# A change to a kernel

A Trainium2 kernel in raw Bass. Each change is traced through the code before it is run; then its result is given, and at the end why.

## The inputs

From the reference program:

~~~python
kernel_name = 'mk_macaron_d1_jaxref_r4_95fe4b'
~~~

The reference program's inputs, by name, type and shape:

~~~text
L0_attn_x: float32 [8, 1024, 256]
L0_attn_ln_g: float32 [256]
L0_attn_ln_b: float32 [256]
L0_attn_Wq: float32 [256, 256]
L0_attn_bq: float32 [256]
L0_attn_Wk: float32 [256, 256]
L0_attn_bk: float32 [256]
L0_attn_Wv: float32 [256, 256]
L0_attn_bv: float32 [256]
L0_attn_Wp: float32 [256, 256]
L0_attn_Wo: float32 [256, 256]
L0_attn_bo: float32 [256]
L0_attn_u_bias: float32 [16, 16]
L0_attn_v_bias: float32 [16, 16]
L0_ffn_weight: float32 [256, 256]
L0_ffn_aux_weight1: float32 [256, 256]
L0_ffn_aux_weight2: float32 [256, 256]
L0_ffn_bias: float32 [256]
~~~

## The kernel

This version passes the check below. Parts that the changes do not touch are left out, as marked.

~~~python
from contextlib import ExitStack
import concourse.bass as bass
from concourse import mybir
F32 = mybir.dt.float32
ALU = mybir.AluOpType
ACT = mybir.ActivationFunctionType
P = 128
B, S, D, H = 8, 1024, 256, 16
DH = D // H
C = D // P
EPS = 1e-5
SCALE = DH ** -0.5
STRIP = 32
GAPS = 4
HALF = S // 2
TILES = S // P
UNITS = H * B
NT = UNITS * TILES
BODY = 2 * TILES
LEAD = 8
READ_LAG = 4
RING = 8
PITCH = S + 1
QUAD = 4
VW = 32
GROUP = 4
ROWS = GROUP * P
# ... lines 28 to 34 stand in the diff
def broadcast_groups(row, n=GROUP):
    return row.unsqueeze(1).to_broadcast([P, n, D])
def row_stats(eng, src, stats):
    for t in range(GROUP):
        ins = eng.bn_stats(stats[:, t, :], src[:, t, :])
    return ins
def row_moments(eng, stats, moments):
    for t in range(GROUP):
        ins = eng.bn_aggr(moments[:, t, :], stats[:, t, :])
    return ins
def normal_rows(eng, src, moments, scale, out):
    for t in range(GROUP):
        ins = eng.tensor_scalar(out[:, t, :], src[:, t, :], moments[:, t, 0:1], scale[:, t:t + 1],
                                ALU.subtract, ALU.mult)
    return ins
def turn_rows(eng, bank0, src, ident):
    for c in range(C):
        for t in range(GROUP):
            ins = eng.transpose(bank0[:, c, t * P:(t + 1) * P], src(t, c), ident[:, :])
    return ins
def rows_times(eng, banks, xT, w):
    for t in range(GROUP):
        for c in range(C):
            ins = eng.matmul(banks[:, t // 2, (t % 2) * D:(t % 2 + 1) * D],
                             xT[:, c, t * P:(t + 1) * P], w[:, c, :], start=(c == 0), stop=(c == C - 1))
    return ins
def front_phase(nc, keep, a):
    with ExitStack() as ctx:
        def sb(name, shape, dt=F32):
            return ctx.enter_context(nc.sbuf_tensor("fr_" + name, shape, dt))
        def ring(n, name, shape, dt=F32):
            return [sb(f"{name}{k}", shape, dt) for k in range(n)]
        def sem(name):
# ... lines 68 to 74 stand in the diff
        ln_b_rep = sb("ln_b_rep", [P, C, P])
        cols = sb("cols", [P, 6, C])
        bv_row = sb("bv_row", [P, D])
# ... lines 78 to 88 stand in the diff
        x1, x1_bo, z1, z2, act_in = (ring(2, n, [P, GROUP, D]) for n in ("x1", "x1_bo", "z1", "z2", "act_in"))
        z1T, z2T = ring(2, "z1T", [P, C, ROWS]), ring(2, "z2T", [P, C, ROWS])
        (stats1, moments1, variance1, scale1), (stats2, moments2, variance2, scale2) = (
            (ring(2, f"stats{n}_", [P, GROUP, 6]), ring(2, f"moments{n}_", [P, GROUP, 2]),
             ring(2, f"variance{n}_", [P, GROUP]), ring(2, f"scale{n}_", [P, GROUP])) for n in (1, 2))
        qk = ring(2, "qk", [P, 3, C, ROWS])
        values = ring(2, "values", [P, H * P])
        ps_a, ps_b = (ctx.enter_context(nc.psum_tensor(f"fr_ps_{n}", [P, 2, 512], F32)) for n in ("a", "b"))
        ps_qk = ctx.enter_context(nc.psum_tensor("fr_ps_qk", [P, 4, 512], F32))
        x_in, x1_out, qk_out, v_out = sems(X_RING, "x_in"), sems(2, "x1_out"), sems(2, "qk_out"), sems(2, "v_out")
        stats1_ready, moments1_ready, variance1_ready, scale1_ready, z1_ready = (
            sem(n + "1_ready") for n in ("stats", "moments", "variance", "scale", "z"))
        stats2_ready, moments2_ready, variance2_ready, scale2_ready, z2_ready = (
            sem(n + "2_ready") for n in ("stats", "moments", "variance", "scale", "z"))
        (turned1, zT1, ffn, biased, tanhed, x1_ready, x1_bo_ready, turned2, zT2, qk_mm, q_copied, k_copied,
         v_mm, v_copied) = (
            sem(n) for n in ("turned1", "zT1", "ffn", "biased", "tanhed", "x1_ready", "x1_bo_ready", "turned2",
# ... lines 106 to 112 stand in the diff
        def chunks(w):
# ... lines 114 to 119 stand in the diff
            def load(g):
                sp.dma_start(x[g % X_RING][:, :, :], rows[:, g, :, :]).then_inc(x_in[g % X_RING], 16)
            load(0)
# ... lines 123 to 129 stand in the diff
            load(4)
            sp.wait_ge(zeroed, 1)
            with nc.allow_non_contiguous_dma(reason="the zero column"):
                sp.dma_start(a["scores"].rearrange("n (t p c) -> p (n t) c", p=P, c=PITCH)[:, :, 0], zeros[:, :])\
                    .then_inc(score_zero, 16)
# ... lines 135 to 141 stand in the diff
                    sp.dma_start(value_rows[b], values[b % 2][:, :].rearrange("p (h n) -> p h n", n=P))\
# ... lines 143 to 153 stand in the diff
                    if real(g + 2 + X_RING):
# ... lines 155 to 164 stand in the diff
            def turn_weights():
                pe.wait_ge(ffn_in, 16 * 4)
                for k, w in enumerate((w_ffn, aux1)):
                    for c in range(C):
                        for r in range(C):
                            ins = pe.transpose(ps_qk[:, k, c * D + r * P:c * D + (r + 1) * P],
                                               w[:, r, c * P:(c + 1) * P], keep["ident"][:, :])
                ins.then_inc(w_turned, 1)
            def second_third():
                pe.wait_ge(w_copied, 1)
                for r in range(C):
                    for k in range(C):
                        ins = pe.matmul(ps_qk[:, 2, r * D:(r + 1) * D], turned_w[:, 1, k, r * P:(r + 1) * P],
# ... lines 178 to 185 stand in the diff
                for i, w in enumerate(("wq", "wk")):
                    for c in range(C):
                        for k in range(C):
                            ins = pe.matmul(ps_b[:, 1, 2 * i + c:2 * i + c + 1], keep[w][:, k, c * P:(c + 1) * P],
                                            cols[:, LN_B, k:k + 1], start=(k == 0), stop=(k == C - 1))
                ins.then_inc(bias_mm, 1)
            def whole_ffn():
                pe.wait_ge(aux_copied, 1)
                for r in range(C):
                    for k in range(C):
                        ins = pe.matmul(ps_qk[:, 3, r * D:(r + 1) * D], turned_w[:, 0, k, r * P:(r + 1) * P],
# ... lines 197 to 203 stand in the diff
                        for k in range(C):
                            ins = pe.matmul(ps_qk[:, 2 * c + n, :], w_pos[:, k, c * P:(c + 1) * P],
                                            pe_T[:, k, n * 512:(n + 1) * 512], start=(k == 0), stop=(k == C - 1))
                ins.then_inc(pos_mm, 1)
            turn_weights()
            biases()
            second_third()
            for g in steps:
                if g == -2:
                    whole_ffn()
                    pe.wait_ge(w3_copied, 1)
                    pe.wait_ge(bq_k_ready, 1)
# ... lines 216 to 230 left out
                if real(g - 1):
# ... lines 232 to 235 left out
                    rows_times(pe, ps_a, z2T[(g - 1) % 2], keep["wv"]).then_inc(v_mm, 1)
# ... lines 237 to 246 left out
                if real(g):
# ... lines 248 to 251 left out
                    else:
                        pe.wait_ge(q_copied, g)
                        pe.wait_ge(k_copied, g)
                    for i, w in enumerate(("wq", "wk")):
                        for f in range(C):
                            for kk in range(C):
                                ins = pe.matmul(ps_qk[:, 2 * i + f, :], keep[w][:, kk, f * P:(f + 1) * P],
                                                z2T[g % 2][:, kk, :], start=(kk == 0), stop=(kk == C - 1))
                    ins.then_inc(qk_mm, 1)
        @block.scalar
# ... lines 262 to 276 stand in the diff
            act.wait_ge(aux_mm, 1)
            act.activation(aux12[:, :, :].rearrange("p c n -> p (c n)"), ps_qk[:, 2, :], ACT.Copy).then_inc(aux_copied, 1)
            for g in steps:
                if g == -2:
# ... lines 281 to 286 stand in the diff
                        act.wait_ge(ffn, g + 2)
                    act.activation(z1T[(g + 3) % 2][:, :, :], ps_a[:, :, :], ACT.Copy).then_inc(zT1, 1)
                if real(g - 1):
# ... lines 290 to 296 stand in the diff
                                qk[k][:, o, f, :].rearrange("p (t u g) -> p t g u", u=P // GAPS, g=GAPS),
                                ps_qk[:, f, :].rearrange("p (t g u) -> p t g u", u=P // GAPS, g=GAPS),
                                ACT.Identity, bias=keep["b_qk"][:, o, f:f + 1])
                    ins.then_inc(q_copied, 1)
                if real(g + 2):
                    act.wait_ge(biased, g + 3)
                    act.activation(act_in[g % 2][:, :, :], act_in[g % 2][:, :, :], ACT.Tanh).then_inc(tanhed, 1)
                if g == -1:
                    act.wait_ge(pos_mm, 1)
                    act.activation(pos[:, :, :].rearrange("p c m -> p (c m)"),
                                   ps_qk[:, :, :].rearrange("p b m -> p (b m)"), ACT.Copy).then_inc(pos_copied, 1)
                if real(g + 1):
                    act.wait_ge(turned2, g + 2)
                    if real(g - 1):
                        act.wait_ge(v_mm, g)
                    act.activation(z2T[(g + 1) % 2][:, :, :], ps_b[:, :, :], ACT.Copy).then_inc(zT2, 1)
        @block.vector
        def _(dve):
            def copy_keys(g):
# ... lines 316 to 322 stand in the diff
                ins.then_inc(k_copied, 1)
            def statistics1(g):
                dve.wait_ge(x_in[g % X_RING], 16 * (g // X_RING + 1))
                row_stats(dve, x[g % X_RING], stats1[g % 2]).then_inc(stats1_ready, 1)
                at_once(dve, stats1_ready, g + 1)
# ... lines 328 to 336 left out
            def add_bias(g):
                dve.wait_ge(ffn, g + 1)
                dve.tensor_tensor(act_in[g % 2][:, :, :], ps_b[:, :, :].rearrange("p a (t d) -> p (a t) d", d=D),
                                  broadcast_groups(keep["b_ffn"][:, :]), ALU.add).then_inc(biased, 1)
# ... lines 341 to 346 left out
            def copy_values(g):
# ... lines 348 to 351 left out
                dst = values[b % 2][:, :].rearrange("p (h t d) -> p t h d", h=H, d=DH)
# ... lines 353 to 364 left out
            def add_bo(g):
                if g > 1:
                    dve.wait_ge(x1_out[g % 2], 16 * (g // 2))
                dve.tensor_tensor(x1_bo[g % 2][:, :, :], x1[g % 2][:, :, :], broadcast_groups(keep["bo"][:, :]),
# ... lines 369 to 371 left out
                if real(g - 2):
                    dve.wait_ge(turned2, g - 1)
                normal_rows(dve, x1[g % 2], moments2[g % 2], scale2[g % 2], z2[g % 2]).then_inc(z2_ready, 1)
            def spread_ln_b():
                dve.wait_ge(bias_in, 16 * BIAS_LOADS)
# ... lines 377 to 384 stand in the diff
                dve.wait_ge(bq_k_ready, 1)
                dve.tensor_tensor(keep["b_qk"][:, 0, :], bq_k[:, 0, :], cols[:, U, :], ALU.add)
                dve.tensor_tensor(keep["b_qk"][:, 1, :], bq_k[:, 0, :], cols[:, V, :], ALU.add)
                dve.tensor_copy(keep["b_qk"][:, 2, :], bq_k[:, 1, :])
                for w in ("wq", "wk", "wv"):
                    for c in range(C):
                        ins = dve.tensor_scalar(keep[w][:, c, :], keep[w][:, c, :], cols[:, LN_G, c:c + 1], None,
                                                ALU.mult)
                ins.then_inc(qkv_scaled, 1)
            dve.memset(keep["minus_half"][:, :], -0.5).then_inc(halved, 1)
            dve.memset(zeros[:, :], 0.0).then_inc(zeroed, 1)
            for g in steps:
# ... lines 397 to 410 left out
                if real(g - 1):
                    copy_values(g - 1)
                if real(g + 2):
                    statistics2(g + 2)
                    add_bo(g + 2)
# ... lines 416 to 422 stand in the diff
                    pool.tensor_tensor(scale1[g % 2][:, :], variance1[g % 2][:, :], keep["minus_half"][:, :], ALU.pow)\
                        .then_inc(scale1_ready, 1)
                if real(g + 2):
                    pool.wait_ge(variance2_ready, g + 3)
                    pool.tensor_tensor(scale2[g % 2][:, :], variance2[g % 2][:, :], keep["minus_half"][:, :], ALU.pow)\
                        .then_inc(scale2_ready, 1)
def attention_phase(nc, keep, a):
    with ExitStack() as ctx:
        def sb(name, shape, dt=F32):
            return ctx.enter_context(nc.sbuf_tensor("at_" + name, shape, dt))
        def psum(name, shape):
            return ctx.enter_context(nc.psum_tensor("at_" + name, shape, F32))
        def sem(name):
            return ctx.enter_context(nc.semaphore("at_" + name))
        def sems(name, n):
            return [sem(f"{name}{k}") for k in range(n)]
        pos_out = sb("pos_out", [P, RING, S])
        pos_in = sb("pos_in", [P, RING, S])
        neg_max = sb("neg_max", [P, RING])
        prob = [sb(f"prob{k}", [P, TILES, QUAD * P]) for k in range(2)]
        left = [sb(f"left{k}", [P, S]) for k in range(2)]
        right = [sb(f"right{k}", [P, HALF]) for k in range(2)]
        v_in = [sb(f"v_in{k}", [P, P]) for k in range(2)]
        v_aug = [sb(f"v_aug{k}", [P, TILES, VW]) for k in range(2)]
        head_T = sb("head_T", [P, QUAD * P])
        inverse = sb("inverse", [P, QUAD])
        head = [sb(f"head{k}", [P, TILES * DH]) for k in range(2)]
# ... lines 450 to 456 stand in the diff
                             "pv_mm", "pv_copied", "head_mm", "inverted", "normed", "v_ready", "cleared", "blanked"))
        class Tile:
            def __init__(self, r, t):
                self.r, self.t = r, t
                self.unit_in_body, self.i = t // TILES, t % TILES
                self.slot, self.side = t % RING, self.unit_in_body % 2
            def count(self, each=1, add=0):
                return self.r * (BODY * each) + (self.t * each + add)
            def rounds(self, n, add=0):
                return self.r * (16 * BODY // n) + 16 * (self.t // n + add)
            def units(self, each=1, add=0):
                return self.r * (2 * each) + (self.unit_in_body * each + add)
            def quads(self, add=0):
# ... lines 470 to 480 stand in the diff
                step(0, t)
            with eng.Fori(1, last) as r:
                for t in range(BODY):
                    step(r, t)
            for t in range(BODY + 8):
                step(last, t)
        score_dram = a["scores"]
# ... lines 488 to 522 stand in the diff
                if t.past(RING):
                    at_once(sp, turned, t.count(2, 2 - 2 * RING))
                src = score_dram[t.side, (t.i * P + 1) * S:(t.i * P + 1 + P) * S]
                sp.dma_start(pos_in[:, t.slot, :], src.rearrange("(g u c) -> u g c", g=GAPS, c=S))\
# ... lines 527 to 553 stand in the diff
                    read_back(Tile(0, w - READ_LAG))
            rounds(sp, step)
            for k in range(2):
# ... lines 557 to 576 stand in the diff
                pe.wait_ge(shifted, t.count(1, 1))
                for n in range(2):
                    if t.past(1):
                        pe.wait_ge(exped, t.count(2, n - 1))
                    for j in range(4):
                        kt = 4 * n + j
                        ins = pe.transpose(ps_turn[:, n, j * P:(j + 1) * P],
                                           pos_in[:, t.slot, kt * P:(kt + 1) * P], keep["ident"][:, :])
                    ins.then_inc(turned, 1)
            def times_values(t, half):
                if half == 0:
                    pe.wait_ge(v_ready, t.units(1, 1))
                    pe.wait_ge(exped, t.count(2, 2 * QUAD))
                    if t.past(QUAD):
                        pe.wait_ge(pv_copied, t.quads())
                for g in range(4):
                    kt = 4 * half + g
                    ins = pe.matmul(ps_pv[VW * g:VW * (g + 1), :], v_aug[t.side][:, kt, :],
                                    prob[t.t // QUAD % 2][:, kt, :], start=(half == 0), stop=(half == 1))
                if half == 1:
                    ins.then_inc(pv_mm, 1)
            def fold(t):
                pe.wait_ge(pv_copied, t.quads(1))
                if t.past(QUAD):
                    pe.wait_ge(normed, t.quads())
                for k in range(QUAD):
                    ins = pe.matmul(ps_head[:, k, 0:VW], head_T[:, k * P:(k + 1) * P], keep["fold"][:, :],
                                    start=True, stop=True)
                ins.then_inc(head_mm, 1)
            def step(r, t):
                if Tile(r, t).real():
                    content_room(Tile(r, t))
# ... lines 609 to 617 stand in the diff
                    times_values(Tile(r, t - 6), 1)
                if t % QUAD == 0 and Tile(r, t - 8).real():
                    fold(Tile(r, t - 8))
# ... lines 621 to 629 stand in the diff
            def copy_positional(t):
                act.wait_ge(pos_mm, t.count(1, 1))
                if t.past(RING):
                    act.wait_ge(written[t.slot], t.rounds(RING))
                act.activation(pos_out[:, t.slot, :], ps_pos[:, :, :].rearrange("p a m -> p (a m)"), ACT.Copy)\
                    .then_inc(pos_copied, 1)
            def exponentials(t):
                if t.i % QUAD == 0 and t.past(2 * QUAD):
                    act.wait_ge(pv_mm, t.quads(-1))
                for n in range(2):
                    act.wait_ge(turned, t.count(2, n + 1))
# ... lines 641 to 653 left out
        def _(dve):
            def total(t):
                dve.wait_ge(con_mm, t.count(1, 1))
                dve.wait_ge(read[t.slot], t.rounds(RING, 1))
                if t.past(RING):
                    dve.wait_ge(shifted, t.count(1, 1 - RING))
                dve.nop(nofuse=True)
                dve.tensor_tensor_reduce(pos_in[:, t.slot, :], ps_con[:, :, :].rearrange("p a m -> p (a m)"),
                                         pos_in[:, t.slot, :], -SCALE, 3.0e38, ALU.add, ALU.min,
                                         neg_max[:, t.slot:t.slot + 1]).then_inc(scored, 1)
# ... lines 664 to 668 left out
            def normalise(t):
# ... lines 670 to 672 left out
                dve.reciprocal(inverse[:, :], ps_head[:, :, DH]).then_inc(inverted, 1)
                dve.wait_ge(inverted, t.quads(1))
                if t.i == 0 and t.past(BODY):
                    dve.wait_ge(head_out[t.side], t.r * 16 + 16 * (t.unit_in_body // 2))
# ... lines 677 to 687 left out
            rounds(dve, step)
        @block.gpsimd
        def _(pool):
            def less_maximum(t):
                at_once(pool, scored, t.count(1, 1))
                pool.tensor_scalar(pos_in[:, t.slot, :], pos_in[:, t.slot, :], -1.0, neg_max[:, t.slot:t.slot + 1],
                                   ALU.mult, ALU.add).then_inc(shifted, 1)
            def copy_values(t):
                pool.wait_ge(vals_in[t.side], t.r * 16 + 16 * (t.unit_in_body // 2 + 1))
                if t.past(BODY):
                    pool.wait_ge(pv_mm, t.units(2, -2))
# ... lines 699 to 713 stand in the diff
            ins.then_inc(cleared, 1)
            rounds(pool, step)
def closing_phase(nc, keep, a):
    with ExitStack() as ctx:
        def ring(n, name, shape, dt=F32):
            return [ctx.enter_context(nc.sbuf_tensor(f"cl_{name}{k}", shape, dt)) for k in range(n)]
        def sem(name):
            return ctx.enter_context(nc.semaphore("cl_" + name))
        def sems(n, name):
            return [sem(f"{name}{k}") for k in range(n)]
        heads = ring(HEAD_RING, "heads", [P, H, P])
        x1_bo, x2 = ring(X1_RING, "x1_bo", [P, GROUP, D]), ring(X2_RING, "x2", [P, GROUP, D])
        z, act_in, out, by_row = (ring(2, n, [P, GROUP, D]) for n in ("z", "act_in", "out", "by_row"))
        head_T, zT = ring(2, "head_T", [P, C, ROWS]), ring(2, "zT", [P, C, ROWS])
        stats, moments = ring(2, "stats", [P, GROUP, 6]), ring(2, "moments", [P, GROUP, 2])
        scale, variance = ring(2, "scale", [P, GROUP]), ring(2, "variance", [P, GROUP])
        ps_head, ps_proj, ps_z, ps_ffn = (ctx.enter_context(nc.psum_tensor("cl_ps_" + n, [P, 2, 512], F32))
                                          for n in ("head", "proj", "z", "ffn"))
        heads_in, x1_in, out_done = sems(HEAD_RING, "heads_in"), sems(X1_RING, "x1_in"), sems(2, "out_done")
        stats_ready, moments_ready, variance_ready, scale_ready, z_ready = (
            sem(n + "_ready") for n in ("stats", "moments", "variance", "scale", "z"))
        regrouped, turned1, headT, proj, x2_ready, turned2, zT_ready, ffn, biased, tanhed, out_ready = (
            sem(n) for n in ("regrouped", "turned1", "headT", "proj", "x2_ready", "turned2", "zT_ready", "ffn", "biased",
# ... lines 737 to 743 stand in the diff
        steps = range(-4, GROUPS + 2)
        @block.sync
        def _(sp):
            def load_heads(b):
                sp.dma_start(heads[b % HEAD_RING][:, :, :], head_rows[b]).then_inc(heads_in[b % HEAD_RING], 16)
# ... lines 749 to 764 left out
            for k in range(2):
                sp.wait_ge(out_done[k], 16 * GROUPS // 2)
        @block.tensor
        def _(pe):
            for g in steps:
# ... lines 770 to 781 left out
                if real(g + 2):
# ... lines 783 to 785 left out
                    rows_times(pe, ps_proj, head_T[g % 2], keep["wo"]).then_inc(proj, 1)
# ... lines 787 to 792 left out
        def _(act):
            for g in steps:
                if real(g + 3):
# ... lines 796 to 798 left out
                    act.activation(head_T[(g + 3) % 2][:, :, :], ps_head[:, :, :], ACT.Copy).then_inc(headT, 1)
# ... lines 800 to 802 left out
                if real(g):
# ... lines 804 to 806 left out
                    act.activation(zT[g % 2][:, :, :], ps_z[:, :, :], ACT.Copy).then_inc(zT_ready, 1)
                if real(g + 4):
# ... lines 809 to 813 left out
                    act.activation(by_row[k][:, :, :].rearrange("p t (h d) -> p t h d", d=DH),
                                   heads[b % HEAD_RING][:, :, k * w:(k + 1) * w].rearrange("p h (t d) -> p t h d", d=DH),
                                   ACT.Copy).then_inc(regrouped, 1)
        @block.vector
        def _(dve):
            def add_bias(g):
# ... lines 820 to 822 left out
                dve.tensor_tensor(act_in[g % 2][:, :, :], ps_ffn[:, :, :].rearrange("p a (t d) -> p (a t) d", d=D),
                                  broadcast_groups(keep["b_ffn"][:, :]), ALU.add).then_inc(biased, 1)
# ... lines 825 to 863 left out
        def _(pool):
            for g in range(GROUPS):
                pool.wait_ge(variance_ready, g + 1)
                pool.tensor_tensor(scale[g % 2][:, :], variance[g % 2][:, :], keep["minus_half"][:, :], ALU.pow)\
                    .then_inc(scale_ready, 1)
def macaron_layer(nc, a):
# ... lines 870 to 877 stand in the diff
    with ExitStack() as ctx:
        def sb(name, shape, dt=F32):
            return ctx.enter_context(nc.sbuf_tensor("keep_" + name, shape, dt))
        keep = {n: sb(n, [P, C, D]) for n in ("wq", "wk", "wv", "wo", "w3")}
        keep |= {n: sb(n, [P, D]) for n in ("b_ffn", "bo", "bv")}
# ... lines 883 to 888 stand in the diff
        closing_phase(nc, keep, a)
_INS = ['L0_attn_x', 'L0_attn_ln_g', 'L0_attn_ln_b', 'L0_attn_Wq', 'L0_attn_bq', 'L0_attn_Wk', 'L0_attn_bk',
        'L0_attn_Wv', 'L0_attn_bv', 'L0_attn_Wp', 'L0_attn_Wo', 'L0_attn_bo', 'L0_attn_u_bias', 'L0_attn_v_bias',
        'L0_ffn_weight', 'L0_ffn_aux_weight1', 'L0_ffn_aux_weight2', 'L0_ffn_bias']
def constants():
    import math
    import numpy as np
    pos = np.arange(S, dtype=np.float32)[:, None]
    div = np.exp(np.arange(0, D, 2, dtype=np.float32) * np.float32(-math.log(10000.0) / D))
    ang = pos * div
    pe = np.stack([np.sin(ang), np.cos(ang)], axis=-1).reshape(S, D)
    return {"pe_T": np.ascontiguousarray(pe.T, dtype=np.float32), "ident": np.eye(P, dtype=np.float32),
            "fold": np.tile(np.eye(VW, dtype=np.float32), (P // VW, 1))}
# ... lines 902 to 916 left out
~~~

## The check

Each version is built for the chip and then run in the instruction-level simulator with its race detector on. The run must end, and the outputs must be finite and agree with the reference within bounds. A version can fail by a data race, a semaphore race, a deadlock, NaN or inf, wrong values, a read of memory that it has not written, or a refusal by the build. The simulator fills memory that was never written with NaN and refuses most reads of bytes that still belong to an earlier tile.

## Change 1, to the kernel above

~~~diff
--- before.py
+++ after.py
@@ -28,7 +28,8 @@
 GROUPS = B * S // ROWS
 HEAD_RING, X1_RING, X2_RING = 3, 4, 5
 X_RING = 5
-BIAS_LOADS = 14
+BIAS_LOADS, VECTOR_LOADS = 4, 14
+QK_STORES = 5 * C
 def at_once(eng, sem, value):
     eng.wait_ge(sem, value)
     eng.nop(nofuse=True)
@@ -68,7 +69,8 @@
             return ctx.enter_context(nc.semaphore("fr_" + name))
         def sems(n, name):
             return [sem(f"{name}{k}") for k in range(n)]
-        w_ffn, aux1, aux2, w_pos = (sb(n, [P, C, D]) for n in ("w_ffn", "aux1", "aux2", "w_pos"))
+        w_ffn, aux1, aux2 = (sb(n, [P, C, D]) for n in ("w_ffn", "aux1", "aux2"))
+        wq_rows, wk_rows, wp_rows, w_pos = (sb(n, [P, C, D]) for n in ("wq_rows", "wk_rows", "wp_rows", "w_pos"))
         pe_T = sb("pe_T", [P, C, S])
         turned_w = sb("turned_w", [P, 2, C, D])
         aux12 = sb("aux12", [P, C, D])
@@ -78,11 +80,11 @@
         bq_k = sb("bq_k", [P, 2, C])
         pos = sb("pos", [P, C, S])
         zeros = sb("zeros", [P, 2 * TILES])
-        ffn_in, bias_in, pos_w_in, score_zero, pos_out = (
-            sem(n) for n in ("ffn_in", "bias_in", "pos_w_in", "score_zero", "pos_out"))
-        (w_turned, w_copied, aux_mm, aux_copied, w3_mm, w3_copied, zeroed, halved, ln_b_spread, bias_mm, bq_k_ready,
+        ffn_in, bias_in, vectors_in, pos_w_in, score_zero, pos_out, pos_keys_in = (
+            sem(n) for n in ("ffn_in", "bias_in", "vectors_in", "pos_w_in", "score_zero", "pos_out", "pos_keys_in"))
+        (qk_dealt, pos_dealt, pos_blank, w_turned, w_copied, aux_mm, aux_copied, w3_mm, w3_copied, zeroed, halved, ln_b_spread, bias_mm, bq_k_ready,
          qkv_scaled, pos_mm, pos_copied) = (
-            sem(n) for n in ("w_turned", "w_copied", "aux_mm", "aux_copied", "w3_mm", "w3_copied", "zeroed", "halved",
+            sem(n) for n in ("qk_dealt", "pos_dealt", "pos_blank", "w_turned", "w_copied", "aux_mm", "aux_copied", "w3_mm", "w3_copied", "zeroed", "halved",
                              "ln_b_spread", "bias_mm", "bq_k_ready", "qkv_scaled", "pos_mm", "pos_copied"))
         LN_G, LN_B, BQ, BK, U, V = range(6)
         x = ring(X_RING, "x", [P, GROUP, D])
@@ -106,7 +108,7 @@
                              "zT2", "qk_mm", "q_copied", "k_copied", "v_mm", "v_copied"))
         rows = a["L0_attn_x"].rearrange("b (g t p) d -> p (b g) t d", p=P, t=GROUP)
         x1_rows = a["x1"].rearrange("(g t p) d -> p g t d", p=P, t=GROUP)
-        value_rows = a["values"].rearrange("(h b) p n -> b p h n", b=B)
+        value_rows = a["values"].rearrange("(b h) p n -> b p h n", b=B)
         block = ctx.enter_context(nc.Block())
         def real(g):
             return 0 <= g < GROUPS
@@ -114,6 +116,8 @@
             return w.rearrange("(c p) n -> p c n", p=P)
         def by_feature(v):
             return v.rearrange("(c p) -> p c", p=P)
+        def dealt(w):
+            return w.rearrange("p (h c d) -> p c h d", c=C, d=DH // C)
         steps = range(-4, GROUPS + 1)
         @block.sync
         def _(sp):
@@ -123,7 +127,7 @@
             for dst, src in ((w_ffn, "L0_ffn_weight"), (aux1, "L0_ffn_aux_weight1"), (aux2, "L0_ffn_aux_weight2")):
                 sp.dma_start(dst[:, :, :], chunks(a[src])).then_inc(ffn_in, 16)
             load(1)
-            sp.dma_start(w_pos[:, :, :], chunks(a["L0_attn_Wp"])).then_inc(pos_w_in, 16)
+            sp.dma_start(wp_rows[:, :, :], chunks(a["L0_attn_Wp"])).then_inc(pos_w_in, 16)
             sp.dma_start(pe_T[:, :, :], chunks(a["pe_T"])).then_inc(pos_w_in, 16)
             load(2)
             load(3)
@@ -135,7 +139,17 @@
             for g in steps:
                 if g == 0:
                     sp.wait_ge(pos_copied, 1)
-                    sp.dma_start(a["pos_rows"].rearrange("(c p) m -> p c m", p=P), pos[:, :, :]).then_inc(pos_out, 16)
+                    for c in range(C):
+                        sp.dma_start(a["pos_rows"][:, c * DH // C:(c + 1) * DH // C, :], pos[:, c, :])\
+                            .then_inc(pos_out, 16)
+                if g == 3:
+                    sp.wait_ge(pos_out, 16 * C)
+                    sp.wait_ge(pos_blank, 1)
+                    for n in range(2):
+                        first = (2 + n) * STRIP
+                        sp.dma_start(keep["pos_keys"][first:first + STRIP:2, :].rearrange("d (h m) -> d h m", h=H),
+                                     a["pos_rows"].rearrange("h d m -> d h m")[:, :, n * HALF:(n + 1) * HALF])\
+                            .then_inc(pos_keys_in, 16)
                 if real(g - 1) and g % 2 == 0:
                     b = (g - 1) // 2
                     sp.wait_ge(v_copied, g)
@@ -143,11 +157,18 @@
                         .then_inc(v_out[b % 2], 16)
                 if real(g - 1):
                     b, k = (g - 1) // 2, (g - 1) % 2
-                    for o, copied in ((2, k_copied), (0, q_copied), (1, q_copied)):
-                        sp.wait_ge(copied, g)
-                        dst = a["qk_rows"][o, b, :, k * ROWS:(k + 1) * ROWS]
-                        sp.dma_start(dst.rearrange("(c p) s -> p c s", p=P), qk[k][:, o, :, :])\
+                    half = DH // C
+                    sp.wait_ge(k_copied, g)
+                    for c in range(C):
+                        sp.dma_start(a["keys"][b * H:(b + 1) * H, k, c * half:(c + 1) * half, :], qk[k][:, 2, c, :])\
                             .then_inc(qk_out[k], 16)
+                    sp.wait_ge(q_copied, g)
+                    for o, slot in ((0, b * H + 1), (1, b * H)):
+                        for c in range(C):
+                            for strip in (2 * o, 2 * o + 1):
+                                sp.dma_start(a["queries"][slot:slot + H, strip, c * half:(c + 1) * half,
+                                                          k * ROWS:(k + 1) * ROWS], qk[k][:, o, c, :])\
+                                    .then_inc(qk_out[k], 16)
                 if real(g + 2):
                     sp.wait_ge(x1_bo_ready, g + 3)
                     sp.dma_start(x1_rows[:, g + 2, :, :], x1_bo[g % 2][:, :, :]).then_inc(x1_out[g % 2], 16)
@@ -155,10 +176,10 @@
                         sp.wait_ge(x1_ready, g + 3)
                         load(g + 2 + X_RING)
             sp.wait_ge(score_zero, 16)
-            sp.wait_ge(pos_out, 16)
+            sp.wait_ge(pos_keys_in, 32)
             for k in range(2):
                 sp.wait_ge(x1_out[k], 16 * GROUPS // 2)
-                sp.wait_ge(qk_out[k], 16 * 3 * GROUPS // 2)
+                sp.wait_ge(qk_out[k], 16 * QK_STORES * GROUPS // 2)
                 sp.wait_ge(v_out[k], 16 * B // 2)
         @block.tensor
         def _(pe):
@@ -178,8 +199,8 @@
                                         aux2[:, k, :], start=(k == 0), stop=(k == C - 1))
                 ins.then_inc(aux_mm, 1)
             def biases():
-                pe.wait_ge(bias_in, 16 * BIAS_LOADS)
                 pe.wait_ge(ln_b_spread, 1)
+                pe.wait_ge(qk_dealt, 1)
                 for k in range(C):
                     pe.matmul(ps_b[:, 0, 0:D], ln_b_rep[:, k, :], keep["wv"][:, k, :], start=(k == 0),
                               stop=(k == C - 1))
@@ -197,7 +218,7 @@
                                         aux12[:, k, :], start=(k == 0), stop=(k == C - 1))
                 ins.then_inc(w3_mm, 1)
             def positions():
-                pe.wait_ge(pos_w_in, 32)
+                pe.wait_ge(pos_dealt, 1)
                 pe.wait_ge(w3_copied, 1)
                 for c in range(C):
                     for n in range(2):
@@ -262,15 +283,21 @@
         def _(act):
             act.dma_start(keep["ident"][:, :], a["ident"]).then_inc(ffn_in, 16)
             with nc.allow_non_contiguous_dma(reason="vectors of 256 by feature"):
-                for k, v in ((LN_B, a["L0_attn_ln_b"]), (LN_G, a["L0_attn_ln_g"]), (BQ, a["L0_attn_bq"]),
-                             (BK, a["L0_attn_bk"]), (U, a["L0_attn_u_bias"].rearrange("h d -> (h d)")),
+                act.dma_start(cols[:, LN_B, :], by_feature(a["L0_attn_ln_b"])).then_inc(bias_in, 16)
+                for w, src in ((keep["wv"], "L0_attn_Wv"), (wq_rows, "L0_attn_Wq"), (wk_rows, "L0_attn_Wk")):
+                    act.dma_start(w[:, :, :], chunks(a[src])).then_inc(bias_in, 16)
+                act.dma_start(cols[:, LN_G, :], by_feature(a["L0_attn_ln_g"])).then_inc(vectors_in, 16)
+                act.dma_start(bv_row[:, :], a["L0_attn_bv"].partition_broadcast(P)).then_inc(vectors_in, 16)
+                for k, v in ((BQ, a["L0_attn_bq"]), (BK, a["L0_attn_bk"]),
+                             (U, a["L0_attn_u_bias"].rearrange("h d -> (h d)")),
                              (V, a["L0_attn_v_bias"].rearrange("h d -> (h d)"))):
-                    act.dma_start(cols[:, k, :], by_feature(v)).then_inc(bias_in, 16)
-            for name, src in (("wv", "L0_attn_Wv"), ("wq", "L0_attn_Wq"), ("wk", "L0_attn_Wk"), ("wo", "L0_attn_Wo")):
-                act.dma_start(keep[name][:, :, :], chunks(a[src])).then_inc(bias_in, 16)
-            for dst, src in ((keep["b_ffn"], "L0_ffn_bias"), (keep["bo"], "L0_attn_bo"), (bv_row, "L0_attn_bv")):
-                act.dma_start(dst[:, :], a[src].partition_broadcast(P)).then_inc(bias_in, 16)
-            act.dma_start(keep["fold"][:, :], a["fold"]).then_inc(bias_in, 16)
+                    for c in range(C):
+                        act.dma_start(cols[:, k, c:c + 1], v.rearrange("(h c d) -> c h d", c=C, d=DH // C)[c])\
+                            .then_inc(vectors_in, 16)
+            act.dma_start(keep["wo"][:, :, :], chunks(a["L0_attn_Wo"])).then_inc(vectors_in, 16)
+            for dst, src in ((keep["b_ffn"], "L0_ffn_bias"), (keep["bo"], "L0_attn_bo")):
+                act.dma_start(dst[:, :], a[src].partition_broadcast(P)).then_inc(vectors_in, 16)
+            act.dma_start(keep["fold"][:, :], a["fold"]).then_inc(vectors_in, 16)
             act.wait_ge(w_turned, 1)
             act.activation(turned_w[:, :, :, :].rearrange("p k c n -> p k (c n)"), ps_qk[:, 0:2, :], ACT.Copy)\
                 .then_inc(w_copied, 1)
@@ -281,6 +308,11 @@
                     act.wait_ge(w3_mm, 1)
                     act.activation(keep["w3"][:, :, :].rearrange("p c n -> p (c n)"), ps_qk[:, 3, :], ACT.Copy)\
                         .then_inc(w3_copied, 1)
+                    act.wait_ge(pos_w_in, 32)
+                    for kk in range(C):
+                        ins = act.activation(w_pos[:, kk, :].rearrange("p (c h d) -> p c h d", c=C, h=H),
+                                             dealt(wp_rows[:, kk, :]), ACT.Copy)
+                    ins.then_inc(pos_dealt, 1)
                 if real(g + 3):
                     act.wait_ge(turned1, g + 4)
                     if real(g + 1):
@@ -290,7 +322,7 @@
                     k = (g - 1) % 2
                     act.wait_ge(qk_mm, g)
                     if g > 2:
-                        act.wait_ge(qk_out[k], 16 * 3 * ((g - 1) // 2))
+                        act.wait_ge(qk_out[k], 16 * QK_STORES * ((g - 1) // 2))
                     for o in range(2):
                         for f in range(C):
                             ins = act.activation(
@@ -316,7 +348,7 @@
                 k = g % 2
                 dve.wait_ge(qk_mm, g + 1)
                 if g > 1:
-                    dve.wait_ge(qk_out[k], 16 * 3 * (g // 2))
+                    dve.wait_ge(qk_out[k], 16 * QK_STORES * (g // 2))
                 for f in range(C):
                     ins = dve.tensor_scalar(qk[k][:, 2, f, :], ps_qk[:, 2 + f, :], keep["b_qk"][:, 2, f:f + 1], None,
                                             ALU.add)
@@ -377,8 +409,14 @@
                 for c in range(C):
                     ins = dve.tensor_copy(ln_b_rep[:, c, :], cols[:, LN_B, c:c + 1].to_broadcast([P, P]))
                 ins.then_inc(ln_b_spread, 1)
+                for w, src in (("wq", wq_rows), ("wk", wk_rows)):
+                    for kk in range(C):
+                        ins = dve.tensor_copy(keep[w][:, kk, :].rearrange("p (c h d) -> p c h d", c=C, h=H),
+                                              dealt(src[:, kk, :]))
+                ins.then_inc(qk_dealt, 1)
             def biases():
                 dve.wait_ge(bias_mm, 1)
+                dve.wait_ge(vectors_in, 16 * VECTOR_LOADS)
                 dve.tensor_tensor(keep["bv"][:, :], ps_b[:, 0, 0:D], bv_row[:, :], ALU.add)
                 dve.tensor_tensor(bq_k[:, :, :].rearrange("p i c -> p (i c)"), ps_b[:, 1, 0:4],
                                   cols[:, BQ:BK + 1, :].rearrange("p i c -> p (i c)"), ALU.add).then_inc(bq_k_ready, 1)
@@ -416,7 +454,9 @@
                     normalise2(g + 2)
         @block.gpsimd
         def _(pool):
+            pool.memset(keep["pos_keys"][P // 2:P, :], 0.0).then_inc(pos_blank, 1)
             pool.wait_ge(halved, 1)
+            pool.wait_ge(pos_blank, 1)
             for g in steps:
                 if real(g + 4):
                     pool.wait_ge(variance1_ready, g + 5)
@@ -450,7 +490,8 @@
         ps_pos, ps_con, ps_turn = (psum(n, [P, 2, 512]) for n in ("ps_pos", "ps_con", "ps_turn"))
         ps_pv, ps_head = psum("ps_pv", [P, 512]), psum("ps_head", [P, QUAD, P])
         written, read = sems("written", RING), sems("read", RING)
-        qv_in, qk_in, vals_in, head_out = (sems(n, 2) for n in ("qv_in", "qk_in", "vals_in", "head_out"))
+        q_in, k_in, vals_in, head_out = (sems(n, 2) for n in ("q_in", "k_in", "vals_in", "head_out"))
+        first_in, p_ready = sem("first_in"), sem("p_ready")
         (pos_mm, pos_copied, con_mm, scored, shifted, turned, exped, pv_mm, pv_copied, head_mm, inverted,
          normed, v_ready, cleared, blanked) = (
             sem(n) for n in ("pos_mm", "pos_copied", "con_mm", "scored", "shifted", "turned", "exped",
@@ -470,11 +511,12 @@
                 return self.r * (BODY // QUAD) + (self.t // QUAD + add)
             def real(self):
                 return not isinstance(self.r, int) or 0 <= self.r * BODY + self.t < NT
+            def last_unit(self):
+                return isinstance(self.r, int) and self.r * 2 + self.unit_in_body == UNITS - 1
             def past(self, n):
                 return not isinstance(self.r, int) or self.r * BODY + self.t - n >= 0
-            def head_batch(self):
-                r = self.r + self.unit_in_body // 2
-                return r // (B // 2), (r % (B // 2)) * 2 + self.side
+            def unit(self):
+                return self.r * 2 + self.unit_in_body
         def rounds(eng, step):
             last = NT // BODY - 1
             for t in range(BODY):
@@ -488,35 +530,31 @@
         block = ctx.enter_context(nc.Block())
         @block.sync
         def _(sp):
-            def rows_of(name, u):
-                h, b = u.head_batch()
-                return a["qk_rows"][{"q_u": 0, "q_v": 1, "k": 2}[name], b, bass.ds(h * DH, DH), :]
-            def load_qv(u):
-                if u.past(BODY):
-                    at_once(sp, pos_mm, u.units(TILES, -TILES))
-                h, _ = u.head_batch()
-                for n, first in enumerate((2 * STRIP, 3 * STRIP)):
-                    sp.dma_start(left[u.side][first:first + STRIP:2, :], rows_of("q_v", u)).then_inc(qv_in[u.side], 16)
-                    sp.dma_start(right[u.side][first:first + STRIP:2, :],
-                                 a["pos_rows"][bass.ds(h * DH, DH), n * HALF:(n + 1) * HALF])\
-                        .then_inc(qv_in[u.side], 16)
-            def load_qk(u):
+            def load_queries(u):
                 if u.past(BODY):
                     at_once(sp, con_mm, u.units(TILES, -TILES))
+                at_once(sp, pos_mm, u.units(TILES))
+                rows = 2 * STRIP if u.last_unit() else P
+                sp.dma_start(left[u.side][0:rows:2, :],
+                             a["queries"][u.unit() + 1].rearrange("s d m -> (s d) m")[0:rows // 2, :])\
+                    .then_inc(q_in[u.side], 16)
+            def load_keys(u):
+                if u.past(BODY):
+                    at_once(sp, con_mm, u.units(TILES, -TILES))
+                sp.dma_start(right[u.side][0:2 * STRIP:2, :], a["keys"][u.unit()].rearrange("n d m -> (n d) m"))\
+                    .then_inc(k_in[u.side], 16)
+            def load_values(u):
+                if u.past(BODY):
                     at_once(sp, v_ready, u.units(1, -1))
-                for n, first in enumerate((0, STRIP)):
-                    sp.dma_start(left[u.side][first:first + STRIP:2, :], rows_of("q_u", u)).then_inc(qk_in[u.side], 16)
-                    sp.dma_start(right[u.side][first:first + STRIP:2, :], rows_of("k", u)[:, n * HALF:(n + 1) * HALF])\
-                        .then_inc(qk_in[u.side], 16)
-                h, b = u.head_batch()
-                sp.dma_start(v_in[u.side][:, :], a["values"][h * B + b, :, :]).then_inc(vals_in[u.side], 16)
+                sp.dma_start(v_in[u.side][:, :], a["values"][u.unit(), :, :]).then_inc(vals_in[u.side], 16)
             def write(w):
                 at_once(sp, pos_copied, w.count(1, 1))
                 dst = score_dram[w.side, w.i * P * PITCH:(w.i + 1) * P * PITCH]
                 sp.dma_start(dst.rearrange("(g u c) -> u g c", g=GAPS, c=PITCH)[:, :, 1:], pos_out[:, w.slot, :])\
                     .then_inc(written[w.slot], 16)
             def read_back(t):
-                at_once(sp, written[t.slot], t.rounds(RING, 1))
+                if t.i == 0:
+                    at_once(sp, written[t.slot], t.rounds(RING, 1))
                 if t.i + 1 < TILES:
                     n = Tile(t.r, t.t + 1)
                     at_once(sp, written[n.slot], n.rounds(RING, 1))
@@ -527,27 +565,27 @@
                     .then_inc(read[t.slot], 16)
             def store_head(t):
                 at_once(sp, normed, t.units(2, 2))
-                h, b = t.head_batch()
-                sp.dma_start(a["heads"][h * B + b, :, :].rearrange("(g u) n -> u g n", g=GAPS), head[t.side][:, :])\
+                sp.dma_start(a["heads"][t.unit(), :, :].rearrange("(g u) n -> u g n", g=GAPS), head[t.side][:, :])\
                     .then_inc(head_out[t.side], 16)
             def step(r, t):
                 w = Tile(r, t + LEAD)
                 if w.real():
-                    if w.i == 0 and Tile(r, t + LEAD + TILES).real():
-                        load_qv(Tile(r, t + LEAD + TILES))
                     write(w)
                 back = Tile(r, t + LEAD - READ_LAG)
                 if back.real():
                     read_back(back)
-                if t % TILES == 1 and Tile(r, t - 1 + TILES).real():
-                    load_qk(Tile(r, t - 1 + TILES))
+                for at, load in ((0, load_queries), (1, load_keys), (2, load_values)):
+                    if t % TILES == at and Tile(r, t - at + TILES).real():
+                        load(Tile(r, t - at + TILES))
                 done = Tile(r, t - TILES)
                 if t % TILES == 5 and done.real():
                     store_head(done)
             sp.wait_ge(blanked, 1)
-            load_qv(Tile(0, 0))
-            load_qv(Tile(0, TILES))
-            load_qk(Tile(0, 0))
+            sp.dma_start(left[1][2 * STRIP:P:2, :], a["queries"][0].rearrange("s d m -> (s d) m")[STRIP:2 * STRIP, :])\
+                .then_inc(first_in, 16)
+            load_queries(Tile(0, 0))
+            load_keys(Tile(0, 0))
+            load_values(Tile(0, 0))
             for w in range(LEAD):
                 write(Tile(0, w))
                 if w >= READ_LAG:
@@ -557,20 +595,21 @@
                 sp.wait_ge(head_out[k], 16 * UNITS // 2)
         @block.tensor
         def _(pe):
-            def strips(t, first, banks, signal):
+            def strips(t, side, first, banks, signal):
                 for n in range(2):
                     rows = slice(first + STRIP * n, first + STRIP * (n + 1))
-                    ins = pe.matmul(banks[:, n, :], left[t.side][rows, t.i * P:(t.i + 1) * P],
-                                    right[t.side][rows, :], start=True, stop=True)
+                    ins = pe.matmul(banks[:, n, :], left[side][rows, t.i * P:(t.i + 1) * P],
+                                    right[side][rows, :], start=True, stop=True)
                 ins.then_inc(signal, 1)
             def content_room(t):
                 if t.i == 0:
-                    pe.wait_ge(qk_in[t.side], t.r * 64 + (t.unit_in_body // 2 + 1) * 64)
+                    pe.wait_ge(q_in[t.side], t.r * 16 + 16)
+                    pe.wait_ge(k_in[t.side], t.r * 16 + 16)
                 if t.past(1):
                     pe.wait_ge(scored, t.count())
             def positional_room(t):
                 if t.i == 0:
-                    pe.wait_ge(qv_in[t.side], t.r * 64 + (t.unit_in_body // 2 + 1) * 64)
+                    pe.wait_ge(p_ready, t.units(1, 1))
                 if t.past(1):
                     pe.wait_ge(pos_copied, t.count())
             def turn(t):
@@ -609,9 +648,9 @@
                 if Tile(r, t + LEAD).real():
                     positional_room(Tile(r, t + LEAD))
                 if Tile(r, t).real():
-                    strips(Tile(r, t), 0, ps_con, con_mm)
+                    strips(Tile(r, t), Tile(r, t).side, 0, ps_con, con_mm)
                 if Tile(r, t + LEAD).real():
-                    strips(Tile(r, t + LEAD), 2 * STRIP, ps_pos, pos_mm)
+                    strips(Tile(r, t + LEAD), Tile(r, t).side, 2 * STRIP, ps_pos, pos_mm)
                 if t % QUAD == 1 and Tile(r, t - 5).real():
                     times_values(Tile(r, t - 5), 0)
                 if t % QUAD == 2 and Tile(r, t - 6).real():
@@ -621,9 +660,10 @@
                 if Tile(r, t - 1).real():
                     turn(Tile(r, t - 1))
             pe.wait_ge(cleared, 1)
+            pe.wait_ge(first_in, 16)
             for t in range(LEAD):
                 positional_room(Tile(0, t))
-                strips(Tile(0, t), 2 * STRIP, ps_pos, pos_mm)
+                strips(Tile(0, t), 1, 2 * STRIP, ps_pos, pos_mm)
             rounds(pe, step)
         @block.scalar
         def _(act):
@@ -699,15 +739,26 @@
                 pool.nop(nofuse=True)
                 pool.tensor_copy(v_aug[t.side][:, :, 0:DH], v_in[t.side][:, :].rearrange("p (j d) -> p j d", d=DH))\
                     .then_inc(v_ready, 1)
+            def copy_pos_keys(u):
+                if u.past(BODY):
+                    pool.wait_ge(pos_mm, u.units(TILES, -TILES))
+                    pool.nop(nofuse=True)
+                pool.tensor_copy(right[1 - u.side][P // 2:P, :],
+                                 keep["pos_keys"][P // 2:P, bass.ds(u.unit() % H * HALF, HALF)]).then_inc(p_ready, 1)
             def step(r, t):
                 if Tile(r, t).real():
                     less_maximum(Tile(r, t))
+                    if t % TILES == 2 and Tile(r, t - 2 + 2 * TILES).real():
+                        copy_pos_keys(Tile(r, t - 2 + 2 * TILES))
                     if t % TILES == 0:
                         copy_values(Tile(r, t))
             for k in range(2):
                 pool.memset(left[k][:, :], 0.0)
                 ins = pool.memset(right[k][:, :], 0.0)
             ins.then_inc(blanked, 1)
+            pool.wait_ge(blanked, 1)
+            copy_pos_keys(Tile(0, 0))
+            copy_pos_keys(Tile(0, TILES))
             for k in range(2):
                 pool.memset(v_aug[k][:, :, DH:DH + 1], 1.0)
                 ins = pool.memset(v_aug[k][:, :, DH + 1:VW], 0.0)
@@ -737,7 +788,7 @@
                              "tanhed", "out_ready"))
         x1_rows = a["x1"].rearrange("(g t p) d -> p g t d", p=P, t=GROUP)
         out_rows = a["out"].rearrange("b (g t p) d -> p (b g) t d", p=P, t=GROUP)
-        head_rows = a["heads"].rearrange("(h b) p n -> b p h n", b=B)
+        head_rows = a["heads"].rearrange("(b h) p n -> b p h n", b=B)
         block = ctx.enter_context(nc.Block())
         def real(g):
             return 0 <= g < GROUPS
@@ -870,8 +921,9 @@
     def scratch(name, shape, dt=F32):
         a[name] = nc.dram_tensor("scratch_" + name, shape, dt, kind="Internal").ap()
     scratch("scores", [2, S * PITCH])
-    scratch("pos_rows", [D, S])
-    scratch("qk_rows", [3, B, D, S])
+    scratch("pos_rows", [H, DH, S])
+    scratch("queries", [UNITS + 1, 4, DH, S])
+    scratch("keys", [UNITS, 2, DH, HALF])
     scratch("values", [UNITS, P, P])
     scratch("heads", [UNITS, P, P])
     scratch("x1", [B * S, D])
@@ -883,6 +935,7 @@
         keep["b_qk"] = sb("b_qk", [P, 3, C])
         keep["minus_half"] = sb("minus_half", [P, GROUP])
         keep["ident"] = sb("ident", [P, P])
+        keep["pos_keys"] = sb("pos_keys", [P, H * HALF])
         keep["fold"] = sb("fold", [P, VW])
         front_phase(nc, keep, a)
         attention_phase(nc, keep, a)
~~~

### Trace

1. Hunks in order.
- Constants: `BIAS_LOADS, VECTOR_LOADS = 4, 14`, `QK_STORES = 10`.
- New SBUF `wq_rows`, `wk_rows`, `wp_rows`; new semaphores `vectors_in`, `pos_keys_in`, `qk_dealt`, `pos_dealt`, `pos_blank`.
- `value_rows` becomes `(b h)`; `dealt` view; Wp loads into `wp_rows`.
- SP: `pos_rows` stored per chunk; `pos_keys` loaded at g == 3; stores to `keys`, `queries`; final waits.
- PE: `biases` waits `qk_dealt`, `positions` waits `pos_dealt`.
- ACT: loads split over `bias_in` and `vectors_in`; copy into `w_pos`; `qk_out` waits rescaled, on DVE too.
- DVE: copies into `keep["wq"]`, `keep["wk"]`; `biases` waits `vectors_in`.
- Pool: memset of `pos_keys[64:128]`.
- Attention: `q_in`, `k_in`, `first_in`, `p_ready`; `unit()`; three loaders; `read_back` wait made conditional; `strips` takes a side; `copy_pos_keys`.
- `head_rows` `(b h)`; new scratch shapes; `keep["pos_keys"]` of [128, 8192].

2. DMA counts. `bias_in`: ln_b plus three weights gives 4, so 64. `vectors_in`: ln_g, bv_row, 4×2 columns, wo, b_ffn, bo, fold gives 1+1+8+1+2+1 = 14, so 224. `qk_out[k]` per group: 2 key stores and 2×2×2 query stores gives 10. `pos_out` 2×16, `pos_keys_in` 2×16. All four match their waits.

3. Waits that left `bias_in`. PE dropped its `bias_in` wait; `ln_b_spread` follows DVE's `dve.wait_ge(bias_in, 16 * BIAS_LOADS)`, so `wv` and `LN_B` have landed. `LN_G`, `bv_row` and columns BQ to V are read in DVE `biases` after `vectors_in` reaches 224. Could `add_bo` or `add_bias` read `bo` or `b_ffn` earlier? Both moved to `vectors_in`, and the DVE call order is partly in lines 397 to 410, which are left out. The printed PE code bounds it: at `g == -2` PE waits `bq_k_ready`, which DVE raises after the `vectors_in` wait. `add_bias(0)` needs `ffn` ≥ 1, whose matmuls need `w3`, copied at g == -2 just before that wait, so they come behind it. `add_bo` reads `x1`, which follows tanh of `act_in`, so it is later still. `fold` and `wo` are read in later phases.

4. Dealt layout. Column h·16 + c·8 + d of Wq moves to c·128 + h·8 + d. Output chunk c then holds head h, feature c·8+d, on partition h·8+d. The bias columns load `(h c d) -> c h d`[c] in the same order. The store `queries[slot:slot+16, strip, c*8:(c+1)*8, 512 columns]` is [16, 8, 512] against a [128, 512] source, the same elements in the same order. Whether the builder pairs these shapes, the Trainium skill does not say. The DVE and ACT copies keep partitions in dim 0, SBUF to SBUF in fp32. The in-place scaling of `wq` follows `bias_mm`, which follows `qk_dealt`.

5. `queries` slots. For o = 0, unit U goes to slot U+1, strips 0 and 1. For o = 1, it goes to slot U, strips 2 and 3. Slot U+1 thus holds q_u of U and q_v of U+1. Slot 128 has no strips 2 and 3; `last_unit()` cuts that load to rows `0:64:2`, 32 source rows. Unit 127 loads at `step(last, 0)`, where r is an int: 63·2+1 = 127. Slot 0 lacks strips 0 and 1, and the first load takes rows 32:64 only. No unwritten DRAM is read. `keys[U]` gives n = k in rows 0..30 and 32..62, as before.

6. `pos_keys`. Pool zeroes partitions 64..127. At g == 3 SP waits `pos_out` 32 and `pos_blank` 1, then fills rows 64:96:2 and 96:128:2 with [16, 16, 512]. `pos_keys_in` 32 is waited before the phase ends. The odd rows hold zeros, so the Pool copy of 64 partitions reads only written bytes. The index `unit() % H * HALF` runs 0..7680, and 7680+512 = 8192.

7. Sides. `LEAD` equals `TILES`, so the positional tile at step t belongs to unit U+1 and uses side U%2: `left` rows 64+ hold q_v(U+1). `copy_pos_keys(u)` writes `right[1 - u.side]`, which for u = U+1 is side U%2. The prologue uses side 1 for unit 0, matching `left[1]` from `first_in` and `right[1]` from `copy_pos_keys(Tile(0, 0))`.

8. Overwriting `left`. `load_queries(u)` overwrites rows read by content of u−2 and positional of u−1. `con_mm ≥ 8(u−1)` covers the first and `pos_mm ≥ 8u` the second. For u = 1 it waits `pos_mm` 8, the prologue, which began after `first_in`. For u = 0 it waits 0. In a middle trip, u = 65 waits 512 and 520; both come from PE work in the steps of unit 63, which depends on earlier SP work only, so no cycle forms.

9. Reading `left`. Each side gets one load per round, so `q_in ≥ 16r+16` is right: unit 0 16, unit 1 16, unit 2 (r = 1) 32, unit 127 1024. `content_room` precedes both `strips` calls, so the positional read of `left[side]` rows 64+ at t.i == 0 is covered too. The next load on that side waits on `con_mm` from PE, so the count cannot be filled by a later DMA.

10. `p_ready`. Copies come in unit order: 0, 1, then U+2 at tile 2 of U, the last being 127 at `step(62, 10)`. PE waits `p_ready ≥ u+1`. The copy for u overwrites keys of u−2 and waits `pos_mm ≥ 8(u−1)`. For u = 2 that is 8; with U = u−2 it is the positional work of unit U, finished a unit earlier. Could `p_ready` jump past a wait? The copy for u+1 needs positional u−1 done; a ≥ wait on a counter from one in-order producer still implies copy u is done. The copy for unit 1 has no wait after unit 0's, but writes the other buffer. Both follow `pool.wait_ge(blanked, 1)`, which orders them behind the memsets, as the Trainium skill's GPSIMD Engine Reference requires between Pool instructions. Keys DMAs touch rows 0..62 only.

11. `read_back`. The dropped wait on `written[t.slot]` for t.i > 0 was made one call earlier, as `n`, with the same value `n.rounds(RING, 1)`. The prologue reads tiles 0..3 and `step(0, 0)` reads tile 4, so the chain is unbroken on SP's own stream. Tile i == 0 keeps its wait.

12. Values and heads. `values` and `heads` both use `(b h)` and `unit()`. `load_values` keeps the `v_ready` wait, and `vals_in` is unchanged.

13. Space per partition in KiB. `keep`: 10+3+32+about 1 = 46. Front: seven weight tiles 14, `pe_T` 8, `turned_w` 4, `aux12` 2, small tiles 2, `pos` 8, `x` 20, five rings 40, transposed rings 16, `qk` 24, `values` 16, about 155; total 201. The Trainium skill's SBUF page gives about 208 usable, leaving 7. Attention: 32+32+32+8+4+1+2+2+1 = 114, plus 46 is 160. Closing: heads 24, `x1_bo` 16, `x2` 20, rings 32+16 = 108, plus 46.

14. No certain fault was found. The riskiest new access is the DMA into `left[u.side]` rows 64+ against positional matmuls of the previous unit, closed by `at_once(sp, pos_mm, u.units(TILES))`. Residual risk lies in the front's space margin, the reshaped DMAs and the register-indexed Pool read. The version is expected to pass.

Verdict before the run: it passes the check (chance of passing: 66 in 100).

### Result

The version failed with a data race.

~~~text
RaceCondition: Serialization hazard (Pool instruction with Q7 core 0 writing SBUF partitions 64-79 then Pool instruction with Q7 core 4 writing SBUF partitions 64-79): the earlier instruction is Pool instruction #44 and engine Pool is only synchronized with Pool instructions through #42 when the current instruction issues; two Q7 cores both reading, or both writing, the same 16 SBUF partitions at the same time can corrupt data and hang the Pool engine (seen on trn2 hardware). Make the Pool engine wait for the earlier instruction's completion before it issues the current one.
Earlier instruction:
I-4956 :  PL TensorCopy out=[dt.float32@at_right0_set+32768:[[512, 64], [1, 512]]] in=[dt.float32@keep_pos_keys_set+524800:[[8192, 64], [1, 512]]]  update:S[at_p_ready]++1
Current instruction:
I-4957 :  PL Memset out=[dt.float32@at_v_aug0_set+16:[[256, 128], [32, 8]]] mode=Const constant=1065353216 
~~~

## Trying a fix

Pool #44 is the second prologue copy, `copy_pos_keys(Tile(0, TILES))`, into `right[0][P // 2:P, :]`. Cores are counted from the operand's start partition, so core 0 serves partitions 64-79. The current instruction, the `v_aug0` memset, starts at partition 0 and gives 64-79 to core 4. Synchronization reaches only #42; `wait_ge(blanked, 1)` precedes the copies. The added `copy_pos_keys` set this off. The same slip stands twice in `step`: the copy follows `less_maximum`, a 128-partition instruction, without waiting for `shifted`, and the next `less_maximum` waits for `scored`, not for the copy. A repair must wait on both sides of a copy. Waiting for `p_ready` inside `copy_pos_keys` serves the prologue and the loop; a wait for `shifted` before the call serves the other side.

~~~diff
--- before.py
+++ after.py
@@ -746,8 +746,10 @@
                 pool.tensor_copy(right[1 - u.side][P // 2:P, :],
                                  keep["pos_keys"][P // 2:P, bass.ds(u.unit() % H * HALF, HALF)]).then_inc(p_ready, 1)
+                at_once(pool, p_ready, u.units(1, 1))
             def step(r, t):
                 if Tile(r, t).real():
                     less_maximum(Tile(r, t))
                     if t % TILES == 2 and Tile(r, t - 2 + 2 * TILES).real():
+                        at_once(pool, shifted, Tile(r, t).count(1, 1))
                         copy_pos_keys(Tile(r, t - 2 + 2 * TILES))
                     if t % TILES == 0:
~~~

Each key copy now starts after the preceding `less_maximum` has completed and ends before any 128-partition Pool instruction issues. The counts are 1 and 2 in the prologue, then 2r+3 and 2r+4 in round r; `shifted` is awaited at the tile just processed. Both are raised by Pool itself before the wait, so no cycle forms. The remaining risk is a second fault later in the attention phase, such as the register-indexed read or the reshaped loads. A pass is more likely than not. Chance of passing: 77 in 100.

The patched version passed the check.

The pass confirms that order on Pool around the copies ends the race; the patched version was not run on a chip. It cures the fault. The `p_ready` and `shifted` waits were not tested apart. In the loop both are needed, because the overlap of the copy with either neighbouring `less_maximum` is the hazard itself. The wait between the two prologue copies, which use the same cores, is not needed. "Each key copy now starts after the preceding `less_maximum`" does not describe the prologue, where no `less_maximum` precedes: the first copy follows the wait for `blanked`, and the second also follows the wait for `p_ready` after the first.

## Why change 1 failed

The rule comes from the message: two Q7 cores must not both read, or both write, the same 16 partitions at once, and it holds even where the tensors differ. Before the change, the printed Pool instructions of the attention phase spanned 128 partitions, so each core met only its own partitions and this hazard asked for no wait. The message reports corruption and hangs on trn2.

The trace in hindsight. Step 10 stopped one line short. It checked what precedes the two prologue copies, "Both follow `pool.wait_ge(blanked, 1)`, which orders them behind the memsets", and never visited what follows them, nor the `less_maximum` before and after the copy in the loop. Its words "requires between Pool instructions" also overstate the page, which asks for a wait where a Pool instruction reads partitions that a different core wrote. "The copy for unit 1 has no wait after unit 0's, but writes the other buffer" argues from the bytes; that pair is in fact safe from this hazard because both copies start at partition 64 and use the same cores. Nowhere did the trace ask which core serves a partition when the operand starts there.

The printed code held a pointer. The change's other half-partition Pool instruction, `pool.memset(keep["pos_keys"][P // 2:P, :], 0.0)`, is followed by `pool.wait_ge(pos_blank, 1)` on Pool itself, although no other front-phase Pool instruction touches `pos_keys`. Step 6 recorded only SP's wait on `pos_blank`. `copy_pos_keys` covers the same partitions and had no such wait until the patched version. In step 2, "All four match their waits" closes a list of five counts, all of which match.

To carry over. When a change adds a Pool compute instruction, count its cores from the start partition of each operand and compare them with those of the Pool instructions before and after it. Where two different cores would both read, or both write, the same 16 partitions, Pool must be ordered behind the earlier instruction's completion before it issues the later one, even where the tensors differ. Where the same core serves the shared partitions, as in the two prologue copies, this hazard asks for no wait.
